# Values taken by transposing the projected queries, with a reworked start-up, buffer rings and per-step order in the attention pipeline

A Trainium2 kernel in raw Bass, reviewed for correctness before it was run.

## The reference

~~~python
import numpy as np
import jax
import jax.numpy as jnp
def _softmax(x, axis=-1):
    return jax.nn.softmax(x, axis=axis)
def _gelu(x):
    return jax.nn.gelu(x, approximate=True)
def _silu(x):
    return jax.nn.silu(x)
def _sigmoid(x):
    return jax.nn.sigmoid(x)
def _layernorm(x, axis=-1, eps=1e-05):
    m = jnp.mean(x, axis=axis, keepdims=True)
    v = jnp.var(x, axis=axis, keepdims=True)
    return (x - m) / jnp.sqrt(v + eps)
def _scatter_add(tgt, idx, src, axis=0):
    return tgt.at[idx].add(src)
def _segment_sum(src, seg, n):
    return jax.ops.segment_sum(src, seg, n)
kernel_name = 'mk_adaln_ffn_d1_seqx_r8_f92179'
def setup_inputs(seed: int=0):
    np.random.seed(seed)
    _w = jnp.asarray
    def _rec_inputs():
        import jax
        import jax.numpy as jnp
        _rk = jax.random.key(seed)
        x = 7.22e-05 + 1 * jax.random.normal(jax.random.fold_in(_rk, 1), (16, 128, 256), jnp.float32)
        _lenS = 128 - jax.random.randint(jax.random.fold_in(_rk, 7), (16,), 0, max(1, 128 // 4) + 1, jnp.int32)
        _lenS2 = 128 - jax.random.randint(jax.random.fold_in(_rk, 8), (16,), 0, max(1, 128 // 4) + 1, jnp.int32)
        cond_2048 = jax.random.bernoulli(jax.random.fold_in(_rk, 11), 0.5063, (16, 256)).astype(jnp.float32)
        return (x, cond_2048)
    x, cond_2048 = _rec_inputs()
    def _L0_cond_setup():
        import jax, jax.numpy as jnp
        import numpy as np
        NH = 8
        NEG = -1e+30
        key = jax.random.key(seed)
        k1, k2, k3, k4 = jax.random.split(key, 4)
        B, D, T = (4, 128, 256)
        x = jax.random.normal(k1, (B, D, T), dtype=jnp.float32)
        mask = jax.random.randint(k2, (B, T), 0, 2).astype(jnp.float32)
        lim = float(np.sqrt(6.0 / (D + D)))
        Wq = jax.random.uniform(k3, (D, D), dtype=jnp.float32, minval=-lim, maxval=lim)
        Wo = jax.random.uniform(k4, (D, D), dtype=jnp.float32, minval=-lim, maxval=lim)
        return {'x': x, 'mask': mask, 'Wq': Wq, 'Wo': Wo}
    _L0_cond_all = _L0_cond_setup()
    _L0_cond_in = {k: v for k, v in _L0_cond_all.items() if k in ('Wq', 'Wo')}
    del _L0_cond_all
    def _L0_ffn_setup():
        import jax, jax.numpy as jnp
        import numpy as np
        B, S, H, I, E = (2, 256, 256, 176, 8)
        TOP_K = 2
        key = jax.random.key(seed)
        k0, k1, k2, k3, k4 = jax.random.split(key, 5)
        scale = float(np.sqrt(2.0 / (H + I)))
        return {'hidden_states': jax.random.normal(k0, (B, S, H), dtype=jnp.float32), 'router_w': jax.random.normal(k1, (E, H), dtype=jnp.float32) * H ** (-0.5), 'gate_w': jax.random.normal(k2, (E, I, H), dtype=jnp.float32) * scale, 'up_w': jax.random.normal(k3, (E, I, H), dtype=jnp.float32) * scale, 'down_w': jax.random.normal(k4, (E, H, I), dtype=jnp.float32) * scale}
    _L0_ffn_all = _L0_ffn_setup()
    _L0_ffn_in = {k: v for k, v in _L0_ffn_all.items() if k in ('router_w', 'gate_w', 'up_w', 'down_w')}
    del _L0_ffn_all
    return {'x': x, 'cond_2048': cond_2048, 'L0_cond_Wq': _L0_cond_in['Wq'], 'L0_cond_Wo': _L0_cond_in['Wo'], 'L0_ffn_router_w': _L0_ffn_in['router_w'], 'L0_ffn_gate_w': _L0_ffn_in['gate_w'], 'L0_ffn_up_w': _L0_ffn_in['up_w'], 'L0_ffn_down_w': _L0_ffn_in['down_w']}
def reference(x, cond_2048, L0_cond_Wq, L0_cond_Wo, L0_ffn_router_w, L0_ffn_gate_w, L0_ffn_up_w, L0_ffn_down_w):
    import jax
    import jax.numpy as jnp
    def _L0_cond_ref(x, mask, Wq, Wo):
        import jax, jax.numpy as jnp
        import numpy as np
        NH = 8
        NEG = -1e+30
        B, D, T = x.shape
        dk = D // NH
        scale = 1.0 / jnp.sqrt(jnp.asarray(dk, x.dtype))
        xt = jnp.transpose(x, (0, 2, 1))
        q = xt @ Wq.T
        qh = q.reshape(B, T, NH, dk).transpose(0, 2, 1, 3)
        scores = scale * jnp.einsum('bhqd,bhkd->bhqk', qh, qh)
        cmask = mask[:, None, None, :]
        rmask = mask[:, None, :, None]
        logits = (scores * cmask + (1.0 - cmask) * NEG) * rmask
        attn = jax.nn.softmax(logits, axis=-1)
        ctx = jnp.einsum('bhqk,bhkd->bhqd', attn, qh)
        ctx = ctx.transpose(0, 2, 1, 3).reshape(B, T, D)
        out = ctx @ Wo.T
        return jnp.transpose(out, (0, 2, 1))
    def _L0_ffn_ref(hidden_states, router_w, gate_w, up_w, down_w):
        import jax, jax.numpy as jnp
        import numpy as np
        B, S, H, I, E = (2, 256, 256, 176, 8)
        TOP_K = 2
        b, s, h = hidden_states.shape
        e = router_w.shape[0]
        x = hidden_states.reshape(-1, h)
        logits = jnp.einsum('th,eh->te', x, router_w)
        top_vals, top_idx = jax.lax.top_k(logits, TOP_K)
        top_w = jax.nn.softmax(top_vals, axis=-1)
        expert = top_idx[:, 0]
        weight = top_w[:, 0]
        gate = jnp.einsum('th,eih->eti', x, gate_w)
        up = jnp.einsum('th,eih->eti', x, up_w)
        act = jax.nn.silu(gate) * up
        out_e = jnp.einsum('eti,ehi->eth', act, down_w)
        combine = jax.nn.one_hot(expert, e, dtype=x.dtype) * weight[:, None]
        out = jnp.einsum('eth,te->th', out_e, combine)
        return out.reshape(b, s, h)
    x = x + _L0_ffn_ref(_L0_cond_ref(x, cond_2048, L0_cond_Wq, L0_cond_Wo), L0_ffn_router_w, L0_ffn_gate_w, L0_ffn_up_w, L0_ffn_down_w)
    return x
_drawn_inputs = setup_inputs
def setup_inputs(seed=0):
    import zlib
    import numpy as np
    out = dict(_drawn_inputs(seed))
    spreads = {}
    factors = {}
    for name, (base, spread) in spreads.items():
        noise = np.random.default_rng([zlib.crc32(name.encode()), seed]).standard_normal(out[name].shape)
        drawn = base * np.exp(spread * noise) if base else spread * noise
        out[name] = jnp.asarray(drawn.astype(out[name].dtype))
    for name, factor in factors.items():
        out[name] = (out[name] * factor).astype(out[name].dtype)
    return out
~~~

## The kernel before

This version passed the check below.

Parts that the change does not touch are left out, as marked.

~~~python
from contextlib import ExitStack
import numpy as np
import concourse.bass as bass
from concourse import mybir
F32 = mybir.dt.float32
BF16 = mybir.dt.bfloat16
I32 = mybir.dt.int32
U32 = mybir.dt.uint32
ALU = mybir.AluOpType
ACT = mybir.ActivationFunctionType
AX = mybir.AxisListType
P = 128
NEG = -1e30
NH = 8
DK = P // NH
SRING = 8
LEFT = (0, 1, 2, 0, 0, 1)
RIGHT = (0, 1, 0, 1, 2, 0)
ROWS = 6 * DK
ROW_MASK = ROWS
ROW_MAX = ROW_MASK + 1
ROWS2 = ROW_MAX + 2
NSTACK = 5
NPARTS = 4
NV = 3
NX = 6
NCOND = 4
def adaln_ffn(nc, x, cond, wqT, wvT, woT, routerT, guT, dnT, out):
    B, D, T = x.shape
    E = routerT.shape[1]
    I2 = guT.shape[2]
    I = I2 // 2
    IR = I - P
    NT = T // P
    VC = 2 * DK
    HG = P // VC
    NG = NH // HG
    TOK = B * D
    NS = TOK // P + E - 1
    HL = T + E
    LG = P
    GATE = HL
    XROW = HL + 1
    ROW = XROW + T
    CX = P + E
    HOT = 11
    assert D == P and NT == 2 and B == 16
    ctx = ExitStack()
    with ctx:
        def sb(name, shape, dt=F32):
            return ctx.enter_context(nc.sbuf_tensor(name, shape, dt))
        def sem(name):
            return ctx.enter_context(nc.semaphore(name))
        def sems(name, n):
            return [sem(f"{name}{i}") for i in range(n)]
        bank = [ctx.enter_context(nc.psum_tensor(f"bank{i}", [P, 512], F32)) for i in range(8)]
        Q, VM, POST, PV = 5, 6, 7, 4
        rows_dram = nc.dram_tensor("rows_dram", [TOK, ROW], F32, kind="Internal").ap()
# ... lines 59 to 65 left out
        iota_p = sb("iota_p", [P, B, NS], BF16)
        iota_b = sb("iota_b", [P, B, NS], BF16)
        iota_s = sb("iota_s", [P, B, NS], BF16)
        fill = sb("fill", [P, E, B])
        tile_e = sb("tile_e", [1, NS, E])
        wq_sb = sb("wq_sb", [P, P])
        wv_sb = sb("wv_sb", [P, P])
        wo_sb = sb("wo_sb", [P, P])
        gu_sb = sb("gu_sb", [P, NT, E, I2])
        dn_sb = sb("dn_sb", [P, E, T])
        dn2_sb = sb("dn2_sb", [IR, E, T])
        cond_sb = sb("cond_sb", [B, T])
        mask2 = sb("mask2", [B, 2, NH, T], BF16)
        cond_all = sb("cond_all", [P, NCOND, T])
        x_sb = sb("x_sb", [P, NX, T])
        q_sb = sb("q_sb", [P, 2, T])
        qm = sb("qm", [P, 2, T])
        rest = sb("rest", [P, 2, T])
        parts = sb("parts", [P, NPARTS, 3, T], BF16)
        stack = [sb(f"stack{r}", [P, 2, NH, T], BF16) for r in range(NSTACK)]
        v_sb = sb("v_sb", [P, NV, NT, NH, VC])
        row_max = sb("row_max", [P, 2, NT, NH])
# ... lines 88 to 137 left out
        values_made = sem("values_made")
        turn_made = sem("turn_made")
        cond_in = sem("cond_in")
        cond_all_in = sems("cond_all_in", NCOND)
        x_in = sems("x_in", NX)
        wq_in = sem("wq_in")
        wv_in = sem("wv_in")
        wo_in = sem("wo_in")
        router_in = sem("router_in")
        experts_in = sem("experts_in")
        mask_made = sem("mask_made")
        x_out = sem("x_out")
        q_done = sem("q_done")
# ... lines 151 to 209 left out
        y_done = sem("y_done")
        y_out = sems("y_out", SRING)
        N_EXPERT_DMAS = 14
        STEPS = B + 4
        def there(b):
            return 0 <= b < B
        block = ctx.enter_context(nc.Block())
        @block.gpsimd
        def _(pool):
            g = nc.gpsimd
            g.memset(ident[:, :], 0.0).then_inc(consts_made, 1)
            pool.wait_ge(consts_made, 1)
            g.affine_select(out=ident[:, :], in_=ident[:, :], compare_op=ALU.not_equal, fill=1.0, base=0,
                            pattern=[[-1, P]], channel_multiplier=1).then_inc(consts_made, 1)
            g.memset(v_sb[:, :, :, :, :], 0.0).then_inc(values_made, 1)
            pool.wait_ge(values_made, 1)
            g.memset(v_sb[:, :, :, :, DK:DK + 1], 1.0).then_inc(values_made, 1)
            pool.wait_ge(consts_made, 2)
            g.tensor_copy(ident_b[:, :], ident[:, :]).then_inc(consts_made, 1)
            g.tensor_copy(turn_rt[:, 0, 0:P], ident[:, :]).then_inc(turn_made, 1)
            g.tensor_copy(turn_rt[:, 1, E:CX], ident[:, :]).then_inc(turn_made, 1)
            def make_parts(b):
                k, r = b % 2, b % NPARTS
                pool.wait_ge(q_copied, b)
                pool.wait_ge(cond_all_in[b % NCOND], 16 * (b // NCOND + 1))
                if b == 2:
                    pool.wait_ge(first_parts, 2)
                g.tensor_tensor(qm[:, k, :], q_sb[:, k, :], cond_all[:, b % NCOND, :], ALU.mult).then_inc(qm_made, 1)
                pool.wait_ge(qm_made, b)
                if b >= NPARTS:
                    old = b - NPARTS
                    pool.wait_ge(stack_in[old % NSTACK], 16 * 12 * (old // NSTACK + 1))
                g.tensor_copy(parts[:, r, 0, :], qm[:, k, :]).then_inc(part0_made, 1)
                pool.wait_ge(part0_made, b)
                g.tensor_tensor(rest[:, k, :], qm[:, k, :], parts[:, r, 0, :], ALU.subtract).then_inc(rest_made, 1)
                g.tensor_tensor(parts[:, r, 1, :], qm[:, k, :], parts[:, r, 0, :], ALU.subtract).then_inc(parts_made, 1)
                pool.wait_ge(rest_made, b)
                pool.wait_ge(parts_made, 2 * b - 1)
                g.tensor_tensor(parts[:, r, 2, :], rest[:, k, :], parts[:, r, 1, :], ALU.subtract).then_inc(parts_made, 1)
            def split_max(b):
                k = b % 2
                pool.wait_ge(max_done, NH * (b + 1))
                if b >= 2:
                    pool.wait_ge(max_turned, b - 1)
                g.tensor_copy(max_parts[:, k, :, 0, :], row_max[:, k, :, :]).then_inc(max_hi_made, 1)
                pool.wait_ge(max_hi_made, b + 1)
                g.tensor_tensor(max_parts[:, k, :, 1, :], row_max[:, k, :, :], max_parts[:, k, :, 0, :],
                                ALU.subtract).then_inc(max_lo_made, 1)
            def add_tokens(b):
                pool.wait_ge(onehot_made, b + 1)
                if b > 0:
                    pool.wait_ge(added, b)
                g.tensor_tensor(earlier[:, b + 1, :], earlier[:, b, :], onehot[:, b, :], ALU.add).then_inc(added, 1)
            def add_gap(b):
                pool.wait_ge(gap_exp, b + 1)
                g.tensor_scalar(gap_1[:, b:b + 1], gap_e[:, b:b + 1], 1.0, None, ALU.add).then_inc(gap_added, 1)
            def iota(ap, pattern, base=0, per_partition=0):
                g.iota(ap, pattern, base=base, channel_multiplier=per_partition,
# ... lines 268 to 273 left out
            for s in range(STEPS):
# ... lines 275 to 294 left out
                if s == 5:
                    iota(fill[:, :, :], [[0, E], [P, B]])
                    iota(tile_e[:, :, :], [[1, NS], [0, E]])
                    pool.wait_ge(iotas_made, 9)
            pool.wait_ge(lo_made, 1)
            for b in range(HOT, B):
                g.tensor_scalar(lo_hot[:, b, :], iota_col[:, :], lo[:, b:b + 1], None, ALU.is_equal).then_inc(rest_hot_made, 1)
            for k in range(3):
                pool.wait_ge(h_out[k], 16 * len(range(k, B, 3)))
            pool.wait_ge(x_out, 16 * B)
            pool.wait_ge(take_made, 1)
            out_rows = out.rearrange("b d t -> (b d) t")
            for n in range(NS + SRING):
                c, m = n % SRING, n - SRING
                if m >= 0:
                    pool.wait_ge(y_done, m + 1)
                    if m == 0:
                        pool.wait_ge(put_made, 1)
                    g.indirect_dma_start(out_rows, bass.IndirectOffsetOnAxis(ap=put_i[:, m:m + 1], axis=0),
                                         y_sb[c][:, :], None, bounds_check=TOK - 1,
                                         oob_is_err=False).then_inc(y_out[c], 16)
                if n < NS:
                    g.indirect_dma_start(got[c][:, :], None, rows_dram[:, :],
                                         bass.IndirectOffsetOnAxis(ap=take_i[:, n:n + 1], axis=0)).then_inc(got_in[c], 16)
            for c in range(SRING):
                pool.wait_ge(y_out[c], 16 * len(range(c, NS, SRING)))
        def load_x(eng, b):
            if b >= NX:
                eng.wait_ge(v_done, b - NX + 1)
            eng.dma_start(x_sb[:, b % NX, :], x[b]).then_inc(x_in[b % NX], 16)
        def load_cond(eng, b):
            if b == NCOND:
                eng.wait_ge(first_masked, 1)
            elif b > NCOND:
                eng.wait_ge(qm_made, b - NCOND)
            eng.dma_start(cond_all[:, b % NCOND, :], cond[b:b + 1, :].to_broadcast([P, T])).then_inc(cond_all_in[b % NCOND], 16)
        def stack_part(eng, b, side, slot):
            part = (LEFT, RIGHT)[side][slot]
            eng.dma_start(stack[b % NSTACK][slot:ROWS:6, side, :, :],
                          parts[:, b % NPARTS, part, :]).then_inc(stack_in[b % NSTACK], 16)
        def need_parts(eng, b):
            if b == 0:
                eng.wait_ge(first_parts, 2)
            else:
                eng.wait_ge(parts_made, 2 * b)
            if b >= NSTACK:
                eng.wait_ge(s2_done, NH * (b - NSTACK + 1))
        def stack_first(eng, side):
            eng.wait_ge(first_hi, 1)
            for slot in range(6):
                if (LEFT, RIGHT)[side][slot] == 0:
                    stack_part(eng, 0, side, slot)
            for part in (1, 2):
                eng.wait_ge(first_parts, part)
                for slot in range(6):
                    if (LEFT, RIGHT)[side][slot] == part:
                        stack_part(eng, 0, side, slot)
        @block.sync
        def _(sp):
            def read_mask(b):
                k = b % NSTACK
                if b == 0:
                    sp.wait_ge(mask_made, 2)
                if b < NSTACK:
                    sp.wait_ge(rows_made, b + 1)
                sp.dma_start(stack[k][ROW_MASK:ROW_MASK + 1, :, :, :], mask2[b:b + 1, :, :, :]).then_inc(mask_in[k], 16)
            def stack_parts(b):
                need_parts(sp, b)
                for slot in range(6):
# ... lines 364 to 366 left out
            def write_row(b):
                sp.wait_ge(gate_made, b + 1)
                sp.dma_start(rows_dram[b * P:(b + 1) * P, 0:XROW], h_sb[:, b % 3, :]).then_inc(h_out[b % 3], 16)
            def write_x(b):
                sp.dma_start(rows_dram[b * P:(b + 1) * P, XROW:ROW], x[b]).then_inc(x_out, 16)
            def load_experts(i):
                if i < 8:
                    k, e = i // 4, i % 4 * 2
                    sp.dma_start(gu_sb[:, k, e:e + 2, :],
                                 guT[e:e + 2, k * P:(k + 1) * P, :].rearrange("e p i -> p e i")).then_inc(experts_in, 16)
                elif i < 12:
                    e = (i - 8) * 2
                    sp.dma_start(dn_sb[:, e:e + 2, :], dnT[e:e + 2, 0:P, :].rearrange("e i t -> i e t")).then_inc(experts_in, 16)
                else:
                    e = (i - 12) * 4
                    sp.dma_start(dn2_sb[:, e:e + 4, :], dnT[e:e + 4, P:I, :].rearrange("e i t -> i e t")).then_inc(experts_in, 16)
            for b in range(4):
                load_x(sp, b)
            stack_first(sp, 0)
            stack_parts(1)
            sp.dma_start(wo_sb[:, :], woT).then_inc(wo_in, 16)
            sp.dma_start(turn_rt[:, 0, P:CX], routerT[0:P, :]).then_inc(router_in, 16)
            sp.dma_start(turn_rt[:, 1, 0:E], routerT[P:2 * P, :]).then_inc(router_in, 16)
            for s in range(STEPS):
                if there(s + 4):
                    load_x(sp, s + 4)
                    load_cond(sp, s + 4)
                if there(s + 2):
                    stack_parts(s + 2)
                    if s == 0:
                        read_mask(0)
                        read_mask(1)
                    read_mask(s + 2)
                if there(s - 5):
                    write_row(s - 5)
                if there(s - 2):
                    write_x(s - 2)
                if 0 <= s - 2 < N_EXPERT_DMAS:
# ... lines 405 to 407 left out
        def _(pe):
            t_ = nc.tensor
            def project_q(b):
                pe.wait_ge(x_in[b % NX], 16 * (b // NX + 1))
                if b == 0:
                    pe.wait_ge(wq_in, 16)
                elif b == 1:
                    pe.wait_ge(first_masked, 1)
                else:
                    pe.wait_ge(q_copied, b - 1)
                t_.matmul(bank[Q][:, 0:T], wq_sb[:, :], x_sb[:, b % NX, :], start=True, stop=True).then_inc(q_done, 1)
            def project_v(b):
                if b == 0:
                    pe.wait_ge(wv_in, 16)
                else:
                    pe.wait_ge(max_copied, b)
                for k in range(NT):
                    mm = t_.matmul(bank[VM][:, T + k * P:T + (k + 1) * P], x_sb[:, b % NX, k * P:(k + 1) * P], wv_sb[:, :],
                                   start=True, stop=True)
                mm.then_inc(v_done, 1)
            def turn_max(b):
                pe.wait_ge(max_lo_made, b + 1)
                pe.wait_ge(v_copied, b + 1)
                if b == 0:
                    pe.wait_ge(consts_made, 3)
                to = bank[VM][:, :].bitcast(BF16)
                for q in range(NT):
                    mm = t_.transpose(to[0:2 * NH, q * P:(q + 1) * P],
                                      max_parts[:, b % 2, q, :, :].rearrange("p a h -> p (a h)"), ident_b[:, :])
                mm.then_inc(max_turned, 1)
            def scores_for_max(b, h):
                k, n = b % NSTACK, NH * b + h
# ... lines 440 to 443 left out
                for q in range(NT):
                    mm = t_.matmul(bank[h % 2][:, q * T:(q + 1) * T], stack[k][0:ROWS, 0, h, q * P:(q + 1) * P],
                                   stack[k][0:ROWS, 1, h, :], start=True, stop=True)
                mm.then_inc(s1_done, 1)
            def scores_for_exp(b, h):
                k, n = b % NSTACK, NH * b + h
# ... lines 450 to 452 left out
                if n >= 2:
                    pe.wait_ge(exp_done, n - 1)
                for q in range(NT):
                    mm = t_.matmul(bank[2 + h % 2][:, q * T:(q + 1) * T], stack[k][0:ROWS2, 0, h, q * P:(q + 1) * P],
                                   stack[k][0:ROWS2, 1, h, :], start=True, stop=True)
                mm.then_inc(s2_done, 1)
            def apply_probs(b, g, k):
                if k == 0:
                    pe.wait_ge(exp_done, NH * b + HG * (g + 1))
                    if g == 0:
                        pe.wait_ge(v_copied, b + 1)
                        if b > 0:
                            pe.wait_ge(pv_copied, b)
                for c in range(HG):
                    mm = t_.matmul(bank[PV][c * VC:(c + 1) * VC, g * T:(g + 1) * T], v_sb[:, b % NV, k, HG * g + c, :],
                                   probs[:, HG * g + c, k, :], start=(k == 0), stop=(k == NT - 1))
                if k == NT - 1:
                    mm.then_inc(pv_done, 1)
            def turn_products(b):
                pe.wait_ge(pv_copied, b + 1)
                if b > 0:
                    pe.wait_ge(h_copied, b)
                for q in range(NT):
                    for g in range(NG):
                        mm = t_.transpose(bank[POST][:, (q * NG + g) * P:(q * NG + g + 1) * P],
                                          pv_sb[:, g, q * P:(q + 1) * P], ident[:, :])
                mm.then_inc(pvT_done, 1)
            def turn_context(b):
                pe.wait_ge(norm_done, b + 1)
# ... lines 482 to 484 left out
                for k in range(NT):
                    mm = t_.matmul(bank[POST][:, k * P:k * P + CX], ctx_sb[:, k, :], turn_rt[:, k, :],
                                   start=(k == 0), stop=(k == NT - 1), skip_group_check=True)
                mm.then_inc(cx_done, 1)
            def project_out(b):
                pe.wait_ge(cx_copied, b + 1)
                if b == 0:
                    pe.wait_ge(wo_in, 16)
                t_.matmul(bank[POST][:, 0:HL], wo_sb[:, :], cx_sb[:, :], start=True, stop=True).then_inc(h_done, 1)
            project_q(0)
            project_q(1)
            project_q(2)
            for s in range(STEPS):
                for h in range(NH):
                    if there(s):
                        scores_for_max(s, h)
                    if there(s - 2):
                        scores_for_exp(s - 2, h)
                    if h in (0, 1) and there(s - 3):
                        apply_probs(s - 3, 1, h)
                    if h == 2:
                        if there(s - 1):
                            turn_max(s - 1)
                        if there(s + 3):
                            project_q(s + 3)
                    if h == 3 and there(s - 3):
                        turn_products(s - 3)
                    if h == 4 and there(s):
                        project_v(s)
                    if h in (5, 6) and there(s - 2):
                        apply_probs(s - 2, 0, h - 5)
                    if h == 5 and there(s - 3):
                        turn_context(s - 3)
                    if h == 7 and there(s - 3):
                        project_out(s - 3)
            pe.wait_ge(added, B)
            pe.wait_ge(consts_made, 6)
            t_.matmul(bank[0][:, 0:B * E], before[:, :], onehot[:, :, :].rearrange("p b e -> p (b e)"), start=True, stop=False)
            t_.matmul(bank[0][:, 0:B * E], ones_b[:, :], earlier[:, 0:B, :].rearrange("p b e -> p (b e)"), start=False, stop=True)
            t_.matmul(bank[1][:, 0:E], ones_b[:, :], earlier[:, B, :], start=True, stop=True).then_inc(ranks_done, 1)
            pe.wait_ge(cols_made, 1)
            order = list(range(HOT, B)) + list(range(HOT))
            pe.wait_ge(rest_hot_made, B - HOT)
            for b in order:
                if b < HOT:
                    pe.wait_ge(lo_hot_made, b + 1)
                mm = t_.matmul(bank[2][:, 0:2 * NS], lo_hot[:, b, :], cols[:, b, :, :].rearrange("p a s -> p (a s)"),
                               start=(b == order[0]), stop=(b == order[-1]))
            mm.then_inc(table_done, 1)
            pe.wait_ge(experts_found, 1)
            pe.wait_ge(experts_in, 16 * N_EXPERT_DMAS)
# ... lines 536 to 556 left out
            def turn_act(n):
# ... lines 558 to 561 left out
                t_.transpose(bank[3][:, 0:P], act_sb[:, m2, 0:P], ident[:, :])
                t_.transpose(bank[3][0:IR, P:2 * P], act_sb[:, m2, P:I], ident[:, :]).then_inc(a_turned, 1)
            def down(n, e):
                m2 = n % 2
# ... lines 566 to 570 left out
                t_.matmul(bank[4 + m2][:, 0:T], actT[0:IR, m2, 1, :],
                          dn2_sb[:, bass.ds(e, 1), :].rearrange("p a t -> p (a t)"),
                          start=False, stop=True).then_inc(dn_done, 1)
            experts = [expert_of(0)]
            for n in range(NS + 3):
# ... lines 576 to 584 left out
                    down(n - 3, experts[n - 3])
        @block.scalar
        def _(act):
            a = nc.scalar
            def copy_q(b):
                act.wait_ge(q_done, b + 1)
                if b >= 3:
                    act.wait_ge(qm_made, b - 2)
                a.copy(q_sb[:, b % 2, :], bank[Q][:, 0:T]).then_inc(q_copied, 1)
            def copy_v(b):
                act.wait_ge(v_done, b + 1)
                if b == 0:
                    act.wait_ge(values_made, 2)
                if b >= NV:
                    act.wait_ge(pv_done, NG * (b - NV + 1))
                a.copy(v_sb[:, b % NV, :, :, 0:DK],
                       bank[VM][:, T:2 * T].rearrange("p (k h c) -> p k h c", k=NT, h=NH)).then_inc(v_copied, 1)
            def exponential(b, h):
                act.wait_ge(s2_done, NH * b + h + 1)
                if h % HG == 0 and b > 0:
                    act.wait_ge(pv_done, NG * (b - 1) + h // HG + 1)
                a.activation(probs[:, h, :, :].rearrange("p k t -> p (k t)"), bank[2 + h % 2][:, 0:NT * T], ACT.Exp,
                             scale=float(DK) ** -0.5).then_inc(exp_done, 1)
            def copy_products(b):
                act.wait_ge(pv_done, NG * (b + 1))
                if b > 0:
                    act.wait_ge(pvT_done, b)
                a.copy(pv_sb[:, :, :].rearrange("p g t -> p (g t)"), bank[PV][:, :]).then_inc(pv_copied, 1)
            def copy_context(b):
                act.wait_ge(cx_done, b + 1)
                if b > 0:
                    act.wait_ge(h_done, b)
                a.copy(cx_sb[:, :], bank[POST][:, 0:HL]).then_inc(cx_copied, 1)
            def copy_hidden(b):
                act.wait_ge(h_done, b + 1)
                if b >= 3:
                    act.wait_ge(h_out[b % 3], 16 * (b // 3))
                a.copy(h_sb[:, b % 3, 0:HL], bank[POST][:, 0:HL]).then_inc(h_copied, 1)
            def exp_gap(b):
                act.wait_ge(gap_made, b + 1)
                a.activation(gap_e[:, b:b + 1], gap[:, b:b + 1], ACT.Exp).then_inc(gap_exp, 1)
            def write_max(b):
                k = b % 2
                act.wait_ge(max_copied, b + 1)
                act.dma_start(stack[b % NSTACK][ROW_MAX:ROW_MAX + 2, 1, :, :], max_rows[:, k, :]).then_inc(max_in[k], 16)
            act.dma_start(wq_sb[:, :], wqT).then_inc(wq_in, 16)
            load_cond(act, 0)
            load_cond(act, 1)
            load_cond(act, 2)
            act.dma_start(wv_sb[:, :], wvT).then_inc(wv_in, 16)
            load_cond(act, 3)
            act.dma_start(cond_sb[:, :], cond).then_inc(cond_in, 16)
            copy_q(1)
            stack_first(act, 1)
            copy_q(2)
            need_parts(act, 1)
            for slot in range(2, 6):
                stack_part(act, 1, 1, slot)
            for s in range(STEPS):
                for h in range(NH):
                    if there(s - 2):
                        exponential(s - 2, h)
                    if h % 2 == 0 and there(s + 2):
# ... lines 648 to 652 left out
                    if h == 1 and there(s - 3):
                        copy_products(s - 3)
                    if h == 2 and there(s + 3):
                        copy_q(s + 3)
                    if h == 3 and there(s - 1):
                        write_max(s - 1)
                    if h == 4 and there(s - 4):
                        exp_gap(s - 4)
                    if h == 5 and there(s):
                        copy_v(s)
                    if h == 6 and there(s - 3):
                        copy_context(s - 3)
            act.wait_ge(gap_exp, B)
            a.activation(silu[:, 0, 0:B], gap[:, :], ACT.Silu)
            for n in range(NS + 3):
                if n < NS:
                    act.wait_ge(g_turned, n + 1)
                    if n >= 2:
                        act.wait_ge(gu_done, n - 1)
                    a.copy(gotT[:, n % 2, :, :].rearrange("p k s -> p (k s)"), bank[0][:, 0:2 * P]).then_inc(g_copied, 1)
                m = n - 1
                if 0 <= m < NS:
# ... lines 675 to 679 left out
                if 0 <= m < NS:
# ... lines 681 to 683 left out
                    a.copy(actT[:, m % 2, 0, :], bank[3][:, 0:P])
                    a.copy(actT[0:IR, m % 2, 1, :], bank[3][0:IR, P:2 * P]).then_inc(a_copied, 1)
        @block.vector
        def _(dve):
            v = nc.vector
            minus_pair = float(np.frombuffer(np.array([0xBF80BF80], np.uint32).tobytes(), np.float32)[0])
            def minus_rows(k):
                v.memset(stack[k][ROW_MASK:P, 0, :, :].rearrange("p h t -> p (h t)").bitcast(F32), minus_pair).then_inc(rows_made, 1)
            minus_rows(0)
            dve.wait_ge(q_done, 1)
            dve.wait_ge(cond_all_in[0], 16)
            v.tensor_tensor(qm[:, 0, :], bank[Q][:, 0:T], cond_all[:, 0, :], ALU.mult).then_inc(first_masked, 1)
            dve.wait_ge(first_masked, 1)
            v.tensor_copy(parts[:, 0, 0, :], qm[:, 0, :]).then_inc(first_hi, 1)
            dve.wait_ge(first_hi, 1)
            v.tensor_tensor(rest[:, 0, :], qm[:, 0, :], parts[:, 0, 0, :], ALU.subtract).then_inc(first_rest, 1)
            v.tensor_tensor(parts[:, 0, 1, :], qm[:, 0, :], parts[:, 0, 0, :], ALU.subtract).then_inc(first_parts, 1)
            dve.wait_ge(first_rest, 1)
            dve.wait_ge(first_parts, 1)
            v.tensor_tensor(parts[:, 0, 2, :], rest[:, 0, :], parts[:, 0, 1, :], ALU.subtract).then_inc(first_parts, 1)
            for k in range(1, NSTACK):
                minus_rows(k)
            dve.wait_ge(cond_in, 16)
            all_heads = cond_sb[:, :].rearrange("b (o t) -> b o t", o=1).to_broadcast([B, NH, T])
            v.tensor_scalar(mask2[:, 0, :, :], all_heads, -NEG, NEG, ALU.mult, ALU.add).then_inc(mask_made, 1)
            v.tensor_copy(mask2[:, 1, :, :], all_heads).then_inc(mask_made, 1)
            def reduce_max(b, h):
                dve.wait_ge(s1_done, NH * b + h + 1)
                if h == 0 and b >= 2:
                    dve.wait_ge(max_lo_made, b - 1)
                v.tensor_reduce(row_max[:, b % 2, :, h:h + 1],
                                bank[h % 2][:, 0:NT * T].rearrange("p (q k) -> p q k", q=NT), AX.X, ALU.max).then_inc(max_done, 1)
            def copy_max(b):
                dve.wait_ge(max_turned, b + 1)
                if b >= 2:
                    dve.wait_ge(max_in[b % 2], 16 * (b // 2))
                v.tensor_copy(max_rows[:, b % 2, :], bank[VM][:, :].bitcast(BF16)[0:2 * NH, 0:T]).then_inc(max_copied, 1)
            def normalize(b):
                dve.wait_ge(pvT_done, b + 1)
                if b > 0:
                    dve.wait_ge(cx_done, b)
                pv = bank[POST][:, :].rearrange("p (g c) -> p g c", c=VC)
                v.reciprocal(rsum[:, :], pv[:, :, DK]).then_inc(recip_done, 1)
                dve.wait_ge(recip_done, b + 1)
                v.tensor_tensor(ctx_sb[:, :, :].rearrange("p k (h c) -> p (k h) c", h=NH), pv[:, :, 0:DK],
                                rsum[:, :].rearrange("p (g o) -> p g o", o=1).to_broadcast([P, NT * NH, DK]),
                                ALU.mult).then_inc(norm_done, 1)
            def logits_of(b):
                return h_sb[:, b % 3, LG:LG + E]
            def find_top(b):
                dve.wait_ge(h_copied, b + 1)
                v.max(out=top[:, b % 2, :], in_=logits_of(b)).then_inc(top_made, 1)
            def find_best(b):
                dve.wait_ge(top_made, b + 1)
                v.tensor_tensor(gap[:, b:b + 1], top[:, b % 2, 1:2], top[:, b % 2, 0:1], ALU.subtract).then_inc(gap_made, 1)
                v.max_index(out=best[:, b % 2, :], in_max=top[:, b % 2, :], in_values=logits_of(b)).then_inc(best_made, 1)
            def mark_best(b):
                dve.wait_ge(best_made, b + 1)
                if b == 0:
                    dve.wait_ge(iotas_made, 3)
                v.tensor_tensor(onehot[:, b, :], iota_e[:, :], best[:, b % 2, 0:1].to_broadcast([P, E]),
                                ALU.is_equal).then_inc(onehot_made, 1)
            def make_gate(b):
                dve.wait_ge(gap_added, b + 1)
                v.reciprocal(h_sb[:, b % 3, GATE:GATE + 1], gap_1[:, b:b + 1]).then_inc(gate_made, 1)
            for s in range(STEPS):
                for h in range(NH):
                    if there(s):
                        reduce_max(s, h)
                    if h == 1 and there(s - 4):
                        find_top(s - 4)
                    if h == 2 and there(s - 1):
                        copy_max(s - 1)
                    if h == 3 and there(s - 4):
                        find_best(s - 4)
                        mark_best(s - 4)
                    if h == 4 and there(s - 3):
                        normalize(s - 3)
                    if h == 6 and there(s - 4):
                        make_gate(s - 4)
            marked = [0]
            def mark(ins):
                marked[0] += 1
                ins.then_inc(route_step, 1)
                return marked[0]
            def need(step):
                dve.wait_ge(route_step, step)
            def per_token(ap, n):
                return ap.rearrange("p (b o) -> p b o", o=1).to_broadcast([P, B, n])
            dve.wait_ge(iotas_made, 9)
            dve.wait_ge(ranks_done, 1)
            is_filled = mark(v.tensor_tensor(filled[:, :, :], bank[1][:, 0:E].rearrange("p (e o) -> p e o", o=1).to_broadcast([P, E, B]),
                                             fill[:, :, :], ALU.is_gt))
# ... lines 777 to 816 left out
            v.tensor_scalar(expert_i[:, :], expert_f[:, :], float(E - 1), None, ALU.min).then_inc(experts_found, 1)
            dve.wait_ge(table_done, 1)
            need(mark(v.tensor_scalar(table[:, :], bank[2][:, 0:NS], float(P), -float(P), ALU.mult, ALU.add)))
            need(mark(v.tensor_tensor(token[:, :], table[:, :], bank[2][:, NS:2 * NS], ALU.add)))
            v.tensor_scalar(take_i[:, :], token[:, :], 0.0, None, ALU.max).then_inc(take_made, 1)
            need(mark(v.tensor_scalar(empty[:, :], token[:, :], 0.0, float(2 * TOK), ALU.is_lt, ALU.mult)))
            v.tensor_tensor(put_i[:, :], token[:, :], empty[:, :], ALU.add).then_inc(put_made, 1)
            for n in range(NS + 3):
                m = n - 1
                if 0 <= m < NS:
                    dve.wait_ge(silu_done, m + 1)
                    if m >= 2:
                        dve.wait_ge(a_turned, m - 1)
                    dve.wait_ge(got_in[m % SRING], 16 * (m // SRING + 1))
                    v.scalar_tensor_tensor(out=act_sb[:, m % 2, :], in0=silu[:, m % 2, :], scalar=got[m % SRING][:, GATE:GATE + 1],
                                           in1=bank[1 + m % 2][:, I:I2], op0=ALU.mult, op1=ALU.mult).then_inc(act_done, 1)
                m = n - 3
                if 0 <= m < NS:
                    c = m % SRING
                    dve.wait_ge(dn_done, m + 1)
                    if m >= SRING:
                        dve.wait_ge(y_out[c], 16 * (m // SRING))
                    v.tensor_tensor(y_sb[c][:, :], bank[4 + m % 2][:, 0:T], got[c][:, XROW:ROW], ALU.add).then_inc(y_done, 1)
def kernel(x, cond_2048, L0_cond_Wq, L0_cond_Wo, L0_ffn_router_w, L0_ffn_gate_w, L0_ffn_up_w, L0_ffn_down_w):
    import numpy as np
    import concourse.bacc as bacc
    from concourse import mybir as mb
    from concourse.bass_utils import run_bass_kernel_spmd as run
    dk = L0_cond_Wq.shape[0] // NH
    wqT = np.asarray(L0_cond_Wq).reshape(NH, dk, -1).transpose(2, 1, 0).reshape(-1, NH * dk)
    data = {
        "x": x, "cond": cond_2048, "wqT": wqT, "wvT": np.asarray(L0_cond_Wq).T, "woT": L0_cond_Wo.T, "routerT": L0_ffn_router_w.T,
        "guT": np.concatenate([L0_ffn_gate_w.transpose(0, 2, 1), L0_ffn_up_w.transpose(0, 2, 1)], axis=2),
        "dnT": L0_ffn_down_w.transpose(0, 2, 1),
    }
    nc = bacc.Bacc("TRN2", target_bir_lowering=False, num_devices=1)
    arrays, args = {}, []
    for name, a in data.items():
        a = np.ascontiguousarray(a)
        arrays[f"in_{name}"] = a
        args.append(nc.dram_tensor(f"in_{name}", a.shape, mb.dt.from_np(a.dtype), kind="ExternalInput").ap())
    args.append(nc.dram_tensor("out_0", x.shape, mb.dt.from_np(x.dtype), kind="ExternalOutput").ap())
# ... lines 859 to 862 left out
~~~

## The change

The values are the same projection as the queries, so the kernel drops the separate value weights and matmuls. It keeps each batch's q in a six-slot ring and transposes it on TensorE into token-major values. The first three query projections get PSUM banks of their own so that they need not wait for one another, and dummy matmuls keep the array clocked up while the pipeline fills. The mask rows move to ScalarE, loads are issued a step earlier, and several small steps shift within the loop to shorten the wait chains.

~~~diff
--- before.py
+++ after.py
@@ -22,11 +22,12 @@
 ROWS2 = ROW_MAX + 2
 NSTACK = 5
 NPARTS = 4
 NV = 3
-NX = 6
+NX = 4
+NQ = 6
 NCOND = 4
-def adaln_ffn(nc, x, cond, wqT, wvT, woT, routerT, guT, dnT, out):
+def adaln_ffn(nc, x, cond, wqT, woT, routerT, guT, dnT, out):
     B, D, T = x.shape
     E = routerT.shape[1]
     I2 = guT.shape[2]
     I = I2 // 2
@@ -68,18 +69,17 @@
         iota_s = sb("iota_s", [P, B, NS], BF16)
         fill = sb("fill", [P, E, B])
         tile_e = sb("tile_e", [1, NS, E])
         wq_sb = sb("wq_sb", [P, P])
-        wv_sb = sb("wv_sb", [P, P])
         wo_sb = sb("wo_sb", [P, P])
         gu_sb = sb("gu_sb", [P, NT, E, I2])
         dn_sb = sb("dn_sb", [P, E, T])
         dn2_sb = sb("dn2_sb", [IR, E, T])
         cond_sb = sb("cond_sb", [B, T])
         mask2 = sb("mask2", [B, 2, NH, T], BF16)
         cond_all = sb("cond_all", [P, NCOND, T])
         x_sb = sb("x_sb", [P, NX, T])
-        q_sb = sb("q_sb", [P, 2, T])
+        q_sb = sb("q_sb", [P, NQ, T])
         qm = sb("qm", [P, 2, T])
         rest = sb("rest", [P, 2, T])
         parts = sb("parts", [P, NPARTS, 3, T], BF16)
         stack = [sb(f"stack{r}", [P, 2, NH, T], BF16) for r in range(NSTACK)]
@@ -140,9 +140,8 @@
         cond_in = sem("cond_in")
         cond_all_in = sems("cond_all_in", NCOND)
         x_in = sems("x_in", NX)
         wq_in = sem("wq_in")
-        wv_in = sem("wv_in")
         wo_in = sem("wo_in")
         router_in = sem("router_in")
         experts_in = sem("experts_in")
         mask_made = sem("mask_made")
@@ -212,8 +211,12 @@
         N_EXPERT_DMAS = 14
         STEPS = B + 4
         def there(b):
             return 0 <= b < B
+        def q_home(b):
+            return bank[{0: PV, 2: POST}.get(b, Q)]
+        def q_count(b):
+            return {0: 2, 1: 1}.get(b, b + 1)
         block = ctx.enter_context(nc.Block())
         @block.gpsimd
         def _(pool):
             g = nc.gpsimd
@@ -229,13 +232,13 @@
             g.tensor_copy(turn_rt[:, 0, 0:P], ident[:, :]).then_inc(turn_made, 1)
             g.tensor_copy(turn_rt[:, 1, E:CX], ident[:, :]).then_inc(turn_made, 1)
             def make_parts(b):
                 k, r = b % 2, b % NPARTS
-                pool.wait_ge(q_copied, b)
+                pool.wait_ge(q_copied, q_count(b))
                 pool.wait_ge(cond_all_in[b % NCOND], 16 * (b // NCOND + 1))
                 if b == 2:
                     pool.wait_ge(first_parts, 2)
-                g.tensor_tensor(qm[:, k, :], q_sb[:, k, :], cond_all[:, b % NCOND, :], ALU.mult).then_inc(qm_made, 1)
+                g.tensor_tensor(qm[:, k, :], q_sb[:, b % NQ, :], cond_all[:, b % NCOND, :], ALU.mult).then_inc(qm_made, 1)
                 pool.wait_ge(qm_made, b)
                 if b >= NPARTS:
                     old = b - NPARTS
                     pool.wait_ge(stack_in[old % NSTACK], 16 * 12 * (old // NSTACK + 1))
@@ -319,9 +322,9 @@
             for c in range(SRING):
                 pool.wait_ge(y_out[c], 16 * len(range(c, NS, SRING)))
         def load_x(eng, b):
             if b >= NX:
-                eng.wait_ge(v_done, b - NX + 1)
+                eng.wait_ge(q_done, b - NX + 1)
             eng.dma_start(x_sb[:, b % NX, :], x[b]).then_inc(x_in[b % NX], 16)
         def load_cond(eng, b):
             if b == NCOND:
                 eng.wait_ge(first_masked, 1)
@@ -382,21 +385,25 @@
                     sp.dma_start(dn2_sb[:, e:e + 4, :], dnT[e:e + 4, P:I, :].rearrange("e i t -> i e t")).then_inc(experts_in, 16)
             for b in range(4):
                 load_x(sp, b)
             stack_first(sp, 0)
-            stack_parts(1)
+            load_x(sp, 4)
+            load_cond(sp, 4)
+            need_parts(sp, 1)
+            for slot in range(6):
+                stack_part(sp, 1, 0, slot)
+            stack_parts(2)
+            for b in range(3):
+                read_mask(b)
             sp.dma_start(wo_sb[:, :], woT).then_inc(wo_in, 16)
             sp.dma_start(turn_rt[:, 0, P:CX], routerT[0:P, :]).then_inc(router_in, 16)
             sp.dma_start(turn_rt[:, 1, 0:E], routerT[P:2 * P, :]).then_inc(router_in, 16)
             for s in range(STEPS):
-                if there(s + 4):
-                    load_x(sp, s + 4)
-                    load_cond(sp, s + 4)
-                if there(s + 2):
+                if there(s + 5):
+                    load_x(sp, s + 5)
+                    load_cond(sp, s + 5)
+                if s >= 1 and there(s + 2):
                     stack_parts(s + 2)
-                    if s == 0:
-                        read_mask(0)
-                        read_mask(1)
                     read_mask(s + 2)
                 if there(s - 5):
                     write_row(s - 5)
                 if there(s - 2):
@@ -410,22 +417,24 @@
             def project_q(b):
                 pe.wait_ge(x_in[b % NX], 16 * (b // NX + 1))
                 if b == 0:
                     pe.wait_ge(wq_in, 16)
-                elif b == 1:
-                    pe.wait_ge(first_masked, 1)
-                else:
-                    pe.wait_ge(q_copied, b - 1)
-                t_.matmul(bank[Q][:, 0:T], wq_sb[:, :], x_sb[:, b % NX, :], start=True, stop=True).then_inc(q_done, 1)
-            def project_v(b):
-                if b == 0:
-                    pe.wait_ge(wv_in, 16)
-                else:
+                elif b == 3:
+                    pe.wait_ge(q_copied, q_count(1))
+                elif b > 3:
+                    pe.wait_ge(q_copied, q_count(b - 1))
+                t_.matmul(q_home(b)[:, 0:T], wq_sb[:, :], x_sb[:, b % NX, :], start=True, stop=True).then_inc(q_done, 1)
+            def turn_values(b):
+                pe.wait_ge(q_copied, max(q_count(0), q_count(b)))
+                if b > 0:
                     pe.wait_ge(max_copied, b)
                 for k in range(NT):
-                    mm = t_.matmul(bank[VM][:, T + k * P:T + (k + 1) * P], x_sb[:, b % NX, k * P:(k + 1) * P], wv_sb[:, :],
-                                   start=True, stop=True)
+                    mm = t_.transpose(bank[VM][:, T + k * P:T + (k + 1) * P], q_sb[:, b % NQ, k * P:(k + 1) * P],
+                                      ident[:, :])
                 mm.then_inc(v_done, 1)
+            def keep_warm(n):
+                for _ in range(n):
+                    t_.matmul(bank[3][:, 0:P], ident[:, :], ident[:, :], start=True, stop=True)
             def turn_max(b):
                 pe.wait_ge(max_lo_made, b + 1)
                 pe.wait_ge(v_copied, b + 1)
                 if b == 0:
@@ -455,20 +464,19 @@
                 for q in range(NT):
                     mm = t_.matmul(bank[2 + h % 2][:, q * T:(q + 1) * T], stack[k][0:ROWS2, 0, h, q * P:(q + 1) * P],
                                    stack[k][0:ROWS2, 1, h, :], start=True, stop=True)
                 mm.then_inc(s2_done, 1)
-            def apply_probs(b, g, k):
-                if k == 0:
-                    pe.wait_ge(exp_done, NH * b + HG * (g + 1))
-                    if g == 0:
-                        pe.wait_ge(v_copied, b + 1)
-                        if b > 0:
-                            pe.wait_ge(pv_copied, b)
-                for c in range(HG):
-                    mm = t_.matmul(bank[PV][c * VC:(c + 1) * VC, g * T:(g + 1) * T], v_sb[:, b % NV, k, HG * g + c, :],
-                                   probs[:, HG * g + c, k, :], start=(k == 0), stop=(k == NT - 1))
-                if k == NT - 1:
-                    mm.then_inc(pv_done, 1)
+            def apply_probs(b, g):
+                pe.wait_ge(exp_done, NH * b + HG * (g + 1))
+                if g == 0:
+                    pe.wait_ge(v_copied, b + 1)
+                    if b > 0:
+                        pe.wait_ge(pv_copied, b)
+                for k in range(NT):
+                    for c in range(HG):
+                        mm = t_.matmul(bank[PV][c * VC:(c + 1) * VC, g * T:(g + 1) * T], v_sb[:, b % NV, k, HG * g + c, :],
+                                       probs[:, HG * g + c, k, :], start=(k == 0), stop=(k == NT - 1))
+                mm.then_inc(pv_done, 1)
             def turn_products(b):
                 pe.wait_ge(pv_copied, b + 1)
                 if b > 0:
                     pe.wait_ge(h_copied, b)
@@ -490,30 +498,35 @@
                 pe.wait_ge(cx_copied, b + 1)
                 if b == 0:
                     pe.wait_ge(wo_in, 16)
                 t_.matmul(bank[POST][:, 0:HL], wo_sb[:, :], cx_sb[:, :], start=True, stop=True).then_inc(h_done, 1)
+            pe.wait_ge(consts_made, 2)
+            keep_warm(5)
             project_q(0)
             project_q(1)
             project_q(2)
+            keep_warm(24)
             for s in range(STEPS):
                 for h in range(NH):
                     if there(s):
                         scores_for_max(s, h)
                     if there(s - 2):
                         scores_for_exp(s - 2, h)
-                    if h in (0, 1) and there(s - 3):
-                        apply_probs(s - 3, 1, h)
+                    elif s < 2:
+                        keep_warm(2)
+                    if h == 1 and there(s - 3):
+                        apply_probs(s - 3, 1)
                     if h == 2:
                         if there(s - 1):
                             turn_max(s - 1)
                         if there(s + 3):
                             project_q(s + 3)
                     if h == 3 and there(s - 3):
                         turn_products(s - 3)
                     if h == 4 and there(s):
-                        project_v(s)
-                    if h in (5, 6) and there(s - 2):
-                        apply_probs(s - 2, 0, h - 5)
+                        turn_values(s)
+                    if h == 6 and there(s - 2):
+                        apply_probs(s - 2, 0)
                     if h == 5 and there(s - 3):
                         turn_context(s - 3)
                     if h == 7 and there(s - 3):
                         project_out(s - 3)
@@ -587,19 +600,23 @@
         def _(act):
             a = nc.scalar
             def copy_q(b):
                 act.wait_ge(q_done, b + 1)
-                if b >= 3:
-                    act.wait_ge(qm_made, b - 2)
-                a.copy(q_sb[:, b % 2, :], bank[Q][:, 0:T]).then_inc(q_copied, 1)
+                if b == 0:
+                    act.wait_ge(first_masked, 1)
+                if b > NQ:
+                    act.wait_ge(qm_made, b - NQ)
+                if b >= NQ:
+                    act.wait_ge(v_done, b - NQ + 1)
+                a.copy(q_sb[:, b % NQ, :], q_home(b)[:, 0:T]).then_inc(q_copied, 1)
             def copy_v(b):
                 act.wait_ge(v_done, b + 1)
                 if b == 0:
                     act.wait_ge(values_made, 2)
                 if b >= NV:
                     act.wait_ge(pv_done, NG * (b - NV + 1))
                 a.copy(v_sb[:, b % NV, :, :, 0:DK],
-                       bank[VM][:, T:2 * T].rearrange("p (k h c) -> p k h c", k=NT, h=NH)).then_inc(v_copied, 1)
+                       bank[VM][:, T:2 * T].rearrange("p (k c h) -> p k h c", k=NT, h=NH)).then_inc(v_copied, 1)
             def exponential(b, h):
                 act.wait_ge(s2_done, NH * b + h + 1)
                 if h % HG == 0 and b > 0:
                     act.wait_ge(pv_done, NG * (b - 1) + h // HG + 1)
@@ -630,16 +647,20 @@
             act.dma_start(wq_sb[:, :], wqT).then_inc(wq_in, 16)
             load_cond(act, 0)
             load_cond(act, 1)
             load_cond(act, 2)
-            act.dma_start(wv_sb[:, :], wvT).then_inc(wv_in, 16)
             load_cond(act, 3)
             act.dma_start(cond_sb[:, :], cond).then_inc(cond_in, 16)
             copy_q(1)
+            copy_q(0)
             stack_first(act, 1)
             copy_q(2)
+            act.wait_ge(cond_in, 16)
+            all_heads = cond_sb[:, :].rearrange("b (o t) -> b o t", o=1).to_broadcast([B, NH, T])
+            a.activation(mask2[:, 0, :, :], all_heads, ACT.Copy, bias=NEG, scale=-NEG).then_inc(mask_made, 1)
+            a.copy(mask2[:, 1, :, :], all_heads).then_inc(mask_made, 1)
             need_parts(act, 1)
-            for slot in range(2, 6):
+            for slot in range(6):
                 stack_part(act, 1, 1, slot)
             for s in range(STEPS):
                 for h in range(NH):
                     if there(s - 2):
@@ -655,9 +676,9 @@
                     if h == 2 and there(s + 3):
                         copy_q(s + 3)
                     if h == 3 and there(s - 1):
                         write_max(s - 1)
-                    if h == 4 and there(s - 4):
+                    if h == 5 and there(s - 4):
                         exp_gap(s - 4)
                     if h == 5 and there(s):
                         copy_v(s)
                     if h == 6 and there(s - 3):
@@ -691,9 +712,9 @@
                 v.memset(stack[k][ROW_MASK:P, 0, :, :].rearrange("p h t -> p (h t)").bitcast(F32), minus_pair).then_inc(rows_made, 1)
             minus_rows(0)
             dve.wait_ge(q_done, 1)
             dve.wait_ge(cond_all_in[0], 16)
-            v.tensor_tensor(qm[:, 0, :], bank[Q][:, 0:T], cond_all[:, 0, :], ALU.mult).then_inc(first_masked, 1)
+            v.tensor_tensor(qm[:, 0, :], q_home(0)[:, 0:T], cond_all[:, 0, :], ALU.mult).then_inc(first_masked, 1)
             dve.wait_ge(first_masked, 1)
             v.tensor_copy(parts[:, 0, 0, :], qm[:, 0, :]).then_inc(first_hi, 1)
             dve.wait_ge(first_hi, 1)
             v.tensor_tensor(rest[:, 0, :], qm[:, 0, :], parts[:, 0, 0, :], ALU.subtract).then_inc(first_rest, 1)
@@ -702,12 +723,8 @@
             dve.wait_ge(first_parts, 1)
             v.tensor_tensor(parts[:, 0, 2, :], rest[:, 0, :], parts[:, 0, 1, :], ALU.subtract).then_inc(first_parts, 1)
             for k in range(1, NSTACK):
                 minus_rows(k)
-            dve.wait_ge(cond_in, 16)
-            all_heads = cond_sb[:, :].rearrange("b (o t) -> b o t", o=1).to_broadcast([B, NH, T])
-            v.tensor_scalar(mask2[:, 0, :, :], all_heads, -NEG, NEG, ALU.mult, ALU.add).then_inc(mask_made, 1)
-            v.tensor_copy(mask2[:, 1, :, :], all_heads).then_inc(mask_made, 1)
             def reduce_max(b, h):
                 dve.wait_ge(s1_done, NH * b + h + 1)
                 if h == 0 and b >= 2:
                     dve.wait_ge(max_lo_made, b - 1)
@@ -753,14 +770,14 @@
                     if h == 1 and there(s - 4):
                         find_top(s - 4)
                     if h == 2 and there(s - 1):
                         copy_max(s - 1)
-                    if h == 3 and there(s - 4):
+                    if h == 3 and there(s - 3):
+                        normalize(s - 3)
+                    if h == 4 and there(s - 4):
                         find_best(s - 4)
                         mark_best(s - 4)
-                    if h == 4 and there(s - 3):
-                        normalize(s - 3)
-                    if h == 6 and there(s - 4):
+                    if h == 7 and there(s - 4):
                         make_gate(s - 4)
             marked = [0]
             def mark(ins):
                 marked[0] += 1
@@ -844,9 +861,9 @@
     from concourse.bass_utils import run_bass_kernel_spmd as run
     dk = L0_cond_Wq.shape[0] // NH
     wqT = np.asarray(L0_cond_Wq).reshape(NH, dk, -1).transpose(2, 1, 0).reshape(-1, NH * dk)
     data = {
-        "x": x, "cond": cond_2048, "wqT": wqT, "wvT": np.asarray(L0_cond_Wq).T, "woT": L0_cond_Wo.T, "routerT": L0_ffn_router_w.T,
+        "x": x, "cond": cond_2048, "wqT": wqT, "woT": L0_cond_Wo.T, "routerT": L0_ffn_router_w.T,
         "guT": np.concatenate([L0_ffn_gate_w.transpose(0, 2, 1), L0_ffn_up_w.transpose(0, 2, 1)], axis=2),
         "dnT": L0_ffn_down_w.transpose(0, 2, 1),
     }
     nc = bacc.Bacc("TRN2", target_bir_lowering=False, num_devices=1)
~~~

## The check

The check is the build for the chip, then a run in the instruction-level simulator with its race detector on. The run must end, and the outputs must be finite and agree with the reference within bounds. The ways it can end:

A. it passes
B. a data race: two accesses to the same memory (SBUF, PSUM or DRAM) that nothing orders, a PSUM bank conflict among them
C. a semaphore race: a wait that different increments can meet, or an increment or clear that is not ordered with a wait and can change what the wait sees
D. deadlock or hang: instructions wait on each other for ever, whether the build finds the cycle, the simulator stops, or the run times out
E. NaN or inf turns up in an output or on the way
F. wrong values: finite, but they differ from the reference by more than the check allows
G. a read of memory that was never written or still holds another tile's data, or an access out of bounds
H. the build refuses the kernel: no space, an operand or instruction that the hardware rules do not allow, or a check of the builder such as low-precision accumulation
I. the chip stops the program with an error

## The review, before the run

**Count of q copies.** ScalarE runs `copy_q(1)`, `copy_q(0)`, `copy_q(2)`, then 3 and up. `q_copied` is therefore 1, 2, 3, then b+1, exactly what `q_count` returns. All increments come from one in-order engine. `make_parts(1)` needs 1, and `turn_values(1)` takes `max(2, 1)` = 2, which also covers copy 1.

**Borrowed banks.**
- Bank PV: `project_q(0)` writes it, VectorE reads it, and `copy_q(0)` waits for `first_masked`, so the two reads do not collide. Its next writer, `apply_probs(0, 0)`, waits for `v_copied` 1. That follows `v_done` 1, which follows `q_copied` 2.
- Bank POST: `copy_q(2)` reads `project_q(2)`. PE passes `q_copied` 3 in `turn_values(2)` at step 2, before `turn_products(0)` at step 3.
- Bank Q: `project_q(3)` waits for count 1, the copy of batch 1. Each later b waits for `q_count(b - 1)` = b.

**q ring, six slots.** `copy_q(b)` overwrites b-6. Its pool reader is covered by `qm_made` ≥ b-6. Batch 0 has no pool reader, hence `b > NQ`. Its transpose is covered by `v_done` ≥ b-5.

**x ring, four slots.** Only `project_q` reads it now. `load_x(b)` waits for `q_done` ≥ b-3, which is project b-4. Loads 0–3, 4, then s+5 for s = 0..10 cover each batch once. `load_cond` covers 0–3, 4 and 5–15, guarded by `first_masked` or `qm_made`.

**Stack counts.** Batch 1 now gets six left DMAs from sync and six right from scalar. The old `range(2, 6)` on scalar implies that `stack_parts` issues eight, so batch 2 has 8 + 4. Both give the 12 that `make_parts` waits for. `s >= 1` stops batch 2 from being stacked twice, and masks 0–2 are read once before the loop.

**Bank VM.** The chain stays serial: `turn_max(b-1)`, `copy_max`, `max_copied` b, `turn_values(b)`, `copy_v`, `v_copied`, `turn_max(b)`.

**Layout.** wqT columns are c·8+h, so the transposed row is (c, h) within each k. `"p (k c h) -> p k h c"` restores the head order that woT expects. The fp32 transpose with `ident` has the same form as `turn_products`.

**keep_warm.** It waits for `consts_made` 2, and the third increment is issued only after 2, so `ident` is complete. It writes bank 3 only before and during steps 0 and 1. The first reader of bank 3 comes after `scores_for_exp(0, 1)` at step 2, and both writers are PE. Each matmul closes its own group.

**apply_probs.** Four groups are open at once, one per 32-partition quadrant. The Trainium skill's page "PSUM — Partial Sum Buffer" says `first_mm` clears bits per bank and quadrant, so these groups do not disturb each other. Group g=0 closes before g=1 opens, and `pv_done` still counts 2b+g+1.

**Deadlock.** At start-up, sync waits in `read_mask(0)` for scalar's mask. Scalar needs only q copies, `first_parts` and `cond_in` first, and none of these needs a later sync step. In a step, `normalize` at h=3 needs `turn_products` at h=3, which needs `copy_products` at h=1. `exp_gap` at h=5 needs `find_best` at h=4. `make_gate` at h=7 needs the pool's `add_gap`. The pool order that worked with the gate at h=6 also works one slot later. `write_row(b)` runs a step after `make_gate(b)`.

**SBUF.** q adds 4096 bytes per partition, x drops 2048 and wv 512, a net 1536. A rough sum near 200,000 bytes leaves room under 208 KiB.

**Least trust.** `a.activation(mask2[:, 0, :, :], all_heads, ACT.Copy, bias=NEG, scale=-NEG)` depends on Copy taking an immediate bias. The Trainium skill's page "ScalarE: Activation LUTs" gives func(scale·in + bias) with immediates allowed. For a mask of 1 the result is 1e30 − 1e30 = 0, and for 0 it is −1e30, as before. `mask_made` still reaches 2, and scalar waits for `cond_in` itself.

A 88%, B 3%, C 1%, D 2%, E 1%, F 2%, G 1%, H 2%, I 0%.
Forecast: A

## The result

The version passed the check. It also gave the right result on a Trainium2 chip.

## Why

The check passed, so every ordering below held in that run. No earlier try and no run with a part left out is shown. Each slip named here is reasoned from the code and was not run.

**The swapped copy order.** ScalarE issues `copy_q(1)`, then `copy_q(0)`, then `copy_q(2)`. After them `q_copied` stands at 1, 2 and 3. `return {0: 2, 1: 1}.get(b, b + 1)` gives exactly these values. With the old `pool.wait_ge(q_copied, b)`, `make_parts(2)` would pass at 2, after the copy of batch 0. It would then read slot 2 of `q_sb` with no shown wait ordering that read after the copy.

**Bank PV at the start.** `q_home(0)` is `bank[PV]`, and two engines read it: VectorE in the multiply into `qm`, and ScalarE in `copy_q(0)`. The line `act.wait_ge(first_masked, 1)` under `if b == 0` keeps them apart. Without it both could read one bank at once, and the check lists a PSUM bank conflict among its data races. PE writes PV again in `apply_probs(0, 0)` at step 2. At step 0 `turn_values(0)` has already waited for `q_copied` 2.

**Bank POST at the start.** `copy_q(2)` reads it. At step 1 `project_q(4)` waits for `q_count(3)`, which is 4, so that copy is done before `turn_products(0)` at step 3.

**Bank Q.** Batches 0 and 2 live elsewhere, so `project_q(3)` overwrites batch 1. Its wait, `q_count(1)`, is the copy of batch 1. From batch 4 on the wait is for the copy just before.

**The rings.** `q_sb` now has two readers, the pool's multiply and PE's transpose. `copy_q(b)` waits for `qm_made` of at least b-6 and `v_done` of at least b-5, and both mean that batch b-6 has been read. Batch 0 has no pool reader, which is why the first wait says `b > NQ`. The second wait repeats one that ScalarE passed three steps earlier, in `copy_v` of batch b-6, so the transpose would be ordered before the overwrite without it too. The x ring could shrink because the value matmul, its second reader, is gone. `eng.wait_ge(q_done, b - NX + 1)` covers the one reader left.

**Head order.** The columns of `wqT` are c·8+h, so the transposed q comes out as (c, h). `"p (k c h) -> p k h c"` reads it that way. The old `(k h c)` would have mixed heads and channels and given finite wrong values.

**Dummy matmuls.** `keep_warm` writes bank 3 with no wait of its own. The guard `elif s < 2` confines it to the time before `scores_for_exp(0, 1)`. A bare `else` would also run it at the start of step 18, where nothing orders it after ScalarE's read of bank 3 in `exponential(15, 7)`; PE first waits for that read in `apply_probs(15, 1)` at h=1.

**The reordered steps.** In VectorE's order `normalize(s - 3)` at h=3 comes before `find_best(s - 4)` at h=4 and `make_gate` at h=7. `normalize` waits for PE's `turn_products` at h=3, which waits for ScalarE's `copy_products` at h=1. ScalarE reaches `exp_gap` at h=5 and waits there for `find_best`. No shown step on this chain waits for a later one.

**Mask rows.** Copy with `bias=NEG, scale=-NEG` gives 0 for a mask of 1 and -1e30 for 0. The build and the run show that Copy accepts these operands here.

The evidence does not settle the margin on the bounds, the SBUF total, the pool's order in the left-out lines, or whether the change made the kernel faster.

## On a chip

A simulator pass leaves open how the waits and bank accesses fall out under the chip's own timing, including the array clock that `keep_warm` is written to hold up. The Trainium skill's page "TensorE: Matmul & The Clock Gate" says that this clock depends on recent activity. Here the chip run also gave the right result, but no timing of it is shown.

## The review in hindsight

The forecast was right. What decided it was working the semaphores out in issue order: "`q_copied` is therefore 1, 2, 3, then b+1, exactly what `q_count` returns", followed by finding a wait for each reader of the three banks that hold query projections and of the q ring. The (c, h) layout step closed the wrong-value suspicion.

Three points were thinner than they read. "A rough sum near 200,000 bytes" is given without working, although only the net 1536 bytes can be derived from the diff. "The pool order that worked with the gate at h=6 also works one slot later" is asserted, since that order is in left-out lines. The `keep_warm` paragraph states that `keep_warm` writes bank 3 only up to step 1, but does not say that `elif s < 2` is what protects the drain steps, where `there(s - 2)` is false again.

## What to carry to other kernels

When a change reorders the producers behind a counting semaphore, write out the value after each increment and check every wait against that list. When a buffer gains or loses a reader, recheck the wait in front of its next write for each reader that remains. When a PSUM bank is borrowed during start-up, find the wait before its first regular writer and keep its readers on different engines apart. A guard such as `there(s - 2)` is false at both ends of a pipelined loop, so read its else branch for the drain as well as for the fill.
